# A change to a kernel

A Trainium2 kernel in raw Bass. Each change is traced through the code before it is run; then its result is given, and at the end why.

## The inputs

From the reference program:

~~~python
kernel_name = 'mk_sandwich_d1_jaxref_r4_96e569'
~~~

The reference program's inputs, by name, type and shape:

~~~text
L0_attn_hidden_states: float32 [16, 512, 512]
L0_attn_Wq: float32 [512, 512]
L0_attn_bq: float32 [512]
L0_attn_Wk: float32 [512, 512]
L0_attn_bk: float32 [512]
L0_attn_Wv: float32 [512, 512]
L0_attn_bv: float32 [512]
L0_attn_Wo: float32 [512, 512]
L0_attn_bo: float32 [512]
L0_ffn_gate_w: float32 [1408, 512]
L0_ffn_up_w: float32 [1408, 512]
L0_ffn_down_w: float32 [512, 1408]
L0_ffn_gate_s: float32 [1408]
L0_ffn_up_s: float32 [1408]
L0_ffn_down_s: float32 [512]
~~~

## The kernel

This version passes the check below. Parts that the changes do not touch are left out, as marked.

~~~python
from contextlib import ExitStack
import numpy as np
import concourse.bass as bass
from concourse import mybir
F32 = mybir.dt.float32
F16 = mybir.dt.float16
I32 = mybir.dt.int32
ALU = mybir.AluOpType
ACT = mybir.ActivationFunctionType
AX = mybir.AxisListType
RMAX = bass.bass_isa.ReduceOp.max
P = 128
NB, T, C = 16, 512, 512
H, DH = 32, 16
NT = T // P
NC = C // P
INTER = 1408
NI = INTER // P
EPS = 1e-5
EXPONENT_BITS = 0x7F800000
HG = 4
NG = H // HG
SLOT = 64
SHIFT_UNIT = 32768.0
NU = 2 * NT
def held(engine, value):
    return value if isinstance(value, int) else engine.to_reg(value)
def wait_if_any(engine, semaphore, value):
    if not isinstance(value, int) or value > 0:
        engine.wait_ge(semaphore, value)
def power_of_two_scales(dve, nc, link, largest_all, power, scale, unscale, reduced):
    dve.wait_ge(reduced, 1)
    link(nc.vector.tensor_scalar(power, largest_all, 2.0 ** -60, 2.0 ** 60, ALU.max, ALU.min))
    link(nc.vector.tensor_scalar(power.bitcast(I32), power.bitcast(I32), EXPONENT_BITS, None, ALU.bitwise_and))
    link(nc.vector.reciprocal(scale, power))
    link(nc.vector.tensor_scalar(scale, scale, 4.0, None, ALU.mult))
    link(nc.vector.tensor_scalar(unscale, power, 0.25, None, ALU.mult))
def attention_phase(nc, x, wT, bias, rope_cos, rope_sin, x1):
    ctx = ExitStack()
    with ctx:
        def sb(name, shape, dt=F32):
            return ctx.enter_context(nc.sbuf_tensor(name, shape, dt))
        def pb(name, shape, dt=F32):
            return ctx.enter_context(nc.psum_tensor(name, shape, dt))
        def sem(name):
            return ctx.enter_context(nc.semaphore(name))
        w_hi = sb("w_hi", [P, 4, NC, C], F16)
        w_lo = sb("w_lo", [P, 4, NC, C], F16)
        bias_sb = sb("bias_sb", [P, 4, C])
        cos_sb = sb("cos_sb", [P, NT, DH])
        sin_sb = sb("sin_sb", [P, NT, DH])
        ident = sb("ident", [P, P])
        ident16 = sb("ident16", [P, P], F16)
        causal = sb("causal", [P, T])
        neg_half = sb("neg_half", [P, NT])
        largest = sb("largest", [P, 8])
        largest_all = sb("largest_all", [P, 4])
        power = sb("power", [P, 4])
        scale = sb("scale", [P, 4])
        unscale = sb("unscale", [P, 4])
        exp_scale = sb("exp_scale", [P, 1])
        out_unscale = sb("out_unscale", [P, 1])
        xn = sb("xn", [P, NT, C])
        xr = sb("xr", [P, NT, C])
        xT_hi = sb("xT_hi", [P, NC, T], F16)
        xT_lo = sb("xT_lo", [P, NC, T], F16)
        aT_hi = sb("aT_hi", [P, NC, T], F16)
        aT_lo = sb("aT_lo", [P, NC, T], F16)
        qs = sb("qs", [P, NT, H, SLOT], F16)
        ks = sb("ks", [P, NT, H, SLOT], F16)
        vs = sb("vs", [P, NT, H, 32])
        biased = sb("biased", [P, 2, C])
        turned = sb("turned", [P, 2, C])
        roped = sb("roped", [P, 3, C])
        qT = sb("qT", [P, 2, 2, T], F16)
        qmT = sb("qmT", [P, 2, 2, T], F16)
        kTz = [sb(f"kTz{j}", [P, 3, 2, T], F16) for j in range(2)]
        probs = sb("probs", [P, NT, HG, T])
        row_max = sb("row_max", [P, 2, NT, HG])
        shift = sb("shift", [P, NT, HG])
        oT = sb("oT", [P, T])
        recip = sb("recip", [P, NT, HG])
        attn = sb("attn", [P, NT, C])
        stats = sb("stats", [P, NT, 6])
        mv = sb("mv", [P, NT, 2])
        var = sb("var", [P, NT])
        rstd = sb("rstd", [P, NT])
        stats1 = sb("stats1", [P, NT, 6])
        mv1 = sb("mv1", [P, NT, 2])
        var1 = sb("var1", [P, NT])
        rstd1 = sb("rstd1", [P, NT])
        ring = pb("ring", [P, 4, 512])
        narrow = pb("narrow", [P, 2, 512])
        av = pb("av", [P, T])
        turn = pb("turn", [P, T])
        turn16 = turn[:, :].bitcast(F16).rearrange("p (a t) -> p a t", a=2)
        weights_in = sem("weights_in")
        tables_in = sem("tables_in")
        consts = sem("consts")
        largest_ready = sem("largest_ready")
        largest_reduced = sem("largest_reduced")
        setup_step = sem("setup_step")
        setup_done = sem("setup_done")
        x_in = sem("x_in")
        xr_in = sem("xr_in")
        x1_out = sem("x1_out")
        var_ready = sem("var_ready")
        rstd_ready = sem("rstd_ready")
        ln1_step = sem("ln1_step")
        xn_ready = sem("xn_ready")
        narrow_full = sem("narrow_full")
        narrow_free = sem("narrow_free")
        xT_hi_done = sem("xT_hi_done")
        aT_hi_done = sem("aT_hi_done")
        k_and_q_biased = sem("k_and_q_biased")
        turned_done = sem("turned_done")
        roped_done = sem("roped_done")
        qk_hi = sem("qk_hi")
        qk_lo = sem("qk_lo")
        turn_full = sem("turn_full")
        turn_read_act = sem("turn_read_act")
        turn_read_dve = sem("turn_read_dve")
        shift_step = sem("shift_step")
        shift_ready = sem("shift_ready")
        v_full = sem("v_full")
        v_read = sem("v_read")
        st_full = sem("st_full")
        st_read = sem("st_read")
        masked = sem("masked")
        av_done = sem("av_done")
        oT_ready = sem("oT_ready")
        recip_done = sem("recip_done")
        out_full = sem("out_full")
        out_read = sem("out_read")
        out_step = sem("out_step")
        projected_normed = sem("projected_normed")
        var1_ready = sem("var1_ready")
        rstd1_ready = sem("rstd1_ready")
        x1_ready = sem("x1_ready")
        NS = NG * NU
        AHEAD = NU + 5
        START = -2 * NU
        FRONT = NC + 2 * NT
        FRONT_AT = NS - AHEAD
        FRONT_SLOTS = NS - FRONT_AT - 2
        N_NARROW = FRONT + 2 * NS
        V_AT = {START: [(0, c) for c in range(NC)]}
        V_AT |= {START + n - NC + 1: [divmod(n, NC)] for n in range(NC, NT * NC)}
        A_AT = {3 * NU + 2: 0, 5 * NU + 2: 1, 7 * NU + 2: 2}
        WEIGH_LAG = 6
        QT_OF_UNIT = (2, 2, 3, 3, 1, 1, 0, 0)
        def transposes_at(w):
            g, u = divmod(w, NU)
            out = []
            if w == START:
                out.append(("q", 0))
            if u == 1 and g + 2 < NG:
                out.append(("k", g + 2))
            if w in A_AT:
                out.append(("a", A_AT[w]))
            if u == 3 and g + 3 < NG:
                out.append(("q", g + 3))
            if u == 5 and 0 <= g + 1 < NG:
                out.append(("m", g + 1))
            if u == 7 and g >= 1:
                out.append(("o", g - 1))
            return out
        turn_uses = [use for w in range(START, NS) for use in transposes_at(w)] + [("o", NG - 1), ("a", NC - 1)]
        N_TURN = len(turn_uses)
        def read_by(kinds, use):
            return sum(kind in kinds for kind, _ in turn_uses[:use])
        BY_ACT, BY_DVE = read_by("qmk", N_TURN), read_by("koa", N_TURN)
        def weighed_at(w):
            n = (w - WEIGH_LAG) // 2
            return n if n >= 0 and w % 2 == 0 and n < NG * NT else None
        def unit_of_maximum(s):
            g, u = divmod(s, NU)
            return g, QT_OF_UNIT[u], u % 2
        block = ctx.enter_context(nc.Block())
        @block.sync
        def _(sp):
            for n in range(4):
                sp.dma_start(probs[:, n, :, :], wT[n]).then_inc(weights_in, 16)
            for n in range(4):
                sp.dma_start(bias_sb[:, n, :], bias[n]).then_inc(tables_in, 16)
            sp.dma_start(cos_sb[:, :, :], rope_cos).then_inc(tables_in, 16)
            sp.dma_start(sin_sb[:, :, :], rope_sin).then_inc(tables_in, 16)
            sp.dma_start(xn[:, :, :], x[0, :, :, :]).then_inc(x_in, 16)
            sp.dma_start(xr[:, :, :], x[0, :, :, :]).then_inc(xr_in, 16)
            def sequence(i, last):
                if not last:
                    sp.wait_ge(narrow_full, N_NARROW * i + NC)
                    sp.dma_start(xn[:, :, :], x[i + 1, :, :, :]).then_inc(x_in, 16)
                if not isinstance(i, int) or i > 0:
                    sp.wait_ge(x1_ready, i)
                    sp.dma_start(x1[i - 1, :, :, :], xr[:, :, :]).then_inc(x1_out, 16)
                    sp.wait_ge(x1_out, 16 * i)
                    sp.dma_start(xr[:, :, :], x[i, :, :, :]).then_inc(xr_in, 16)
            sequence(0, False)
            with sp.Fori(1, NB - 1) as i:
                sequence(i, False)
            sequence(NB - 1, True)
            sp.wait_ge(x1_ready, NB)
            sp.dma_start(x1[NB - 1, :, :, :], xr[:, :, :]).then_inc(x1_out, 16)
            sp.wait_ge(x1_out, 16 * NB)
        @block.gpsimd
        def _(pool):
            nc.gpsimd.memset(ident[:, :], 0.0).then_inc(consts, 1)
            nc.gpsimd.memset(ident16[:, :], 0.0).then_inc(consts, 1)
            nc.gpsimd.memset(causal[:, :], 0.0).then_inc(consts, 1)
            nc.gpsimd.memset(neg_half[:, :], -0.5).then_inc(consts, 1)
            pool.wait_ge(consts, 4)
            for m in (ident, ident16):
                nc.gpsimd.affine_select(out=m[:, :], in_=m[:, :], compare_op=ALU.not_equal, fill=1.0, base=0,
                                        pattern=[[-1, P]], channel_multiplier=1).then_inc(consts, 1)
            tri = causal[:, T - P:T]
            nc.gpsimd.affine_select(out=tri, in_=tri, compare_op=ALU.is_ge, fill=-1e38, base=0,
                                    pattern=[[-1, P]], channel_multiplier=1).then_inc(consts, 1)
            pool.wait_ge(largest_ready, 1)
            nc.gpsimd.partition_all_reduce(largest_all[:, :], largest[:, 0:4], P, RMAX).then_inc(largest_reduced, 1)
            def inverse_root(i, ready, v, out, done):
                pool.wait_ge(ready, i + 1)
                nc.gpsimd.tensor_tensor(out, v, neg_half[:, :], ALU.pow).then_inc(done, 1)
            def turn_pairs(i, n):
                t = n % NT
                pool.wait_ge(k_and_q_biased, 2 * NT * i + n + 1)
                a = biased[:, n % 2, :].rearrange("p (h d) -> p h d", h=H)
                o = turned[:, n % 2, :].rearrange("p (h d) -> p h d", h=H)
                s = sin_sb[:, t:t + 1, :]
                half = DH // 2
                nc.gpsimd.tensor_tensor(o[:, :, 0:half], a[:, :, half:DH],
                                        s[:, :, 0:half].broadcast_to([P, H, half]), ALU.mult)
                nc.gpsimd.tensor_tensor(o[:, :, half:DH], a[:, :, 0:half],
                                        s[:, :, half:DH].broadcast_to([P, H, half]), ALU.mult).then_inc(turned_done, 1)
            def mask(i, n):
                kt = n % NT
                exps_done = held(pool, NS * i + 2 * n + 2)
                pool.wait_ge(consts, 7)
                pool.wait_ge(st_read, exps_done)
                d = probs[:, kt, :, P * kt:P * kt + P]
                nc.gpsimd.affine_select(out=d, in_=d, compare_op=ALU.is_ge, fill=0.0, base=0,
                                        pattern=[[0, HG], [1, P]], channel_multiplier=-1).then_inc(masked, 1)
            def residual(i):
                pool.wait_ge(xr_in, 16 * (i + 1))
                for t in range(NT):
                    pool.wait_ge(projected_normed, NT * i + t + 1)
                    last = nc.gpsimd.tensor_tensor(xr[:, t, :], xr[:, t, :], attn[:, t, :], ALU.add)
                last.then_inc(x1_ready, 1)
            def sequence(i, last):
                if not isinstance(i, int) or i > 0:
                    inverse_root(i - 1, var1_ready, var1[:, :], rstd1[:, :], rstd1_ready)
                    residual(i - 1)
                for w in range(2, NS + 1):
                    if w % 2 == 0:
                        mask(i, w // 2 - 1)
                    if not last and w == FRONT_AT - 2:
                        inverse_root(i + 1, var_ready, var[:, :], rstd[:, :], rstd_ready)
                    n = w - FRONT_AT - NC - 1
                    if not last and 0 <= n < FRONT_SLOTS - NC:
                        turn_pairs(i + 1, n)
                if not last:
                    for n in range(FRONT_SLOTS - NC, 2 * NT):
                        turn_pairs(i + 1, n)
            inverse_root(0, var_ready, var[:, :], rstd[:, :], rstd_ready)
            for n in range(2 * NT):
                turn_pairs(0, n)
            sequence(0, False)
            with pool.Fori(1, NB - 1) as i:
                sequence(i, False)
            sequence(NB - 1, True)
            inverse_root(NB - 1, var1_ready, var1[:, :], rstd1[:, :], rstd1_ready)
            residual(NB - 1)
        @block.scalar
        def _(act):
            def high_of_x(i, c):
                act.wait_ge(narrow_full, N_NARROW * i + c + 1)
                nc.scalar.activation(xT_hi[:, c, :], narrow[:, c % 2, :], ACT.Copy).then_inc(xT_hi_done, 1)
            def high_of_k_or_q(i, n):
                t = n % NT
                act.wait_ge(roped_done, 2 * NT * i + n + 1)
                src = roped[:, n % 3, :].rearrange("p (h o d) -> p h o d", h=H, o=1).broadcast_to([P, H, 2, DH])
                dst = (ks if n < NT else qs)[:, t, :, :].rearrange("p h (s d) -> p h s d", d=DH)
                dst = dst[:, :, 0:2, :] if n < NT else dst[:, :, 0:3:2, :]
                nc.scalar.activation(dst, src, ACT.Copy).then_inc(qk_hi, 1)
            def front(i, f):
                if f < NC:
                    high_of_x(i, f)
                elif f >= NC + 2:
                    high_of_k_or_q(i, f - NC - 2)
            def high_of_attention(i, c):
                act.wait_ge(turn_full, N_TURN * i + turn_uses.index(("a", c)) + 1)
                nc.scalar.activation(aT_hi[:, c, :], turn[:, :], ACT.Copy).then_inc(aT_hi_done, 1)
            def read_transposed(i, kind, g):
                act.wait_ge(turn_full, N_TURN * i + turn_uses.index((kind, g)) + 1)
                if kind == "k":
                    dst, src = kTz[1][SLOT:P, g % 3, :, :], turn16[SLOT:P]
                else:
                    dst, src = (qT if kind == "q" else qmT)[:, g % 2, :, :], turn16
                nc.scalar.activation(dst, src, ACT.Copy).then_inc(turn_read_act, 1)
            def exponentials(i, w):
                g, u = divmod(w, NU)
                kt, pair = divmod(u, 2)
                if g > 0:
                    act.wait_ge(av_done, NG * NT * i + NT * (g - 1) + kt + 1)
                act.wait_ge(st_full, NS * i + w + 1)
                bank = 2 * (w % 2)
                nc.scalar.activation(probs[:, kt, 2 * pair:2 * pair + 2, P * kt:T], ring[:, bank:bank + 2, 0:T - P * kt],
                                     ACT.Exp, scale=exp_scale[:, 0:1]).then_inc(st_read, 1)
            def read_weighed(i, g):
                act.wait_ge(av_done, NG * NT * i + NT * (g + 1))
                nc.scalar.activation(oT[:, :], av[:, :], ACT.Copy).then_inc(oT_ready, 1)
            def sequence(i, last):
                for w in range(START, NS):
                    g, u = divmod(w, NU)
                    if u == 5 and g >= 1:
                        read_weighed(i, g - 1)
                    if w >= 0:
                        exponentials(i, w)
                    for kind, n in transposes_at(w):
                        if kind in "qmk":
                            read_transposed(i, kind, n)
                        elif kind == "a":
                            high_of_attention(i, n)
                    if not last and 0 <= w - FRONT_AT < FRONT_SLOTS:
                        front(i + 1, w - FRONT_AT)
                if not last:
                    front(i + 1, FRONT - 1)
                read_weighed(i, NG - 1)
                if not last:
                    front(i + 1, FRONT)
                high_of_attention(i, NC - 1)
                if not last:
                    front(i + 1, FRONT + 1)
            act.wait_ge(setup_done, 1)
            for f in range(FRONT + 2):
                front(0, f)
            with act.Fori(0, NB - 1) as i:
                sequence(i, False)
            sequence(NB - 1, True)
        @block.vector
        def _(dve):
            steps = [0]
            def setup(ins):
                steps[0] += 1
                ins.then_inc(setup_step, 1)
                dve.wait_ge(setup_step, steps[0])
            nc.vector.memset(qs[:, :, :, :], 0.0)
            nc.vector.memset(ks[:, :, :, :], 0.0)
            nc.vector.memset(vs[:, :, :, :], 0.0)
            nc.vector.memset(kTz[0][:, :, :, :], 0.0)
            setup(nc.vector.memset(kTz[1][:, :, :, :], 0.0))
            nc.vector.memset(ks[:, :, :, 3 * DH:3 * DH + 2], SHIFT_UNIT)
            setup(nc.vector.memset(vs[:, :, :, DH:DH + 1], 1.0))
            dve.wait_ge(weights_in, 64)
            dve.wait_ge(tables_in, 96)
            for n in range(4):
                nc.vector.tensor_reduce(largest[:, n:n + 1], probs[:, n, :, :], AX.XY, ALU.max,
                                        apply_absolute_value=True)
                last = nc.vector.tensor_reduce(largest[:, 4 + n:5 + n], bias_sb[:, n, :], AX.X, ALU.max,
                                               apply_absolute_value=True)
            setup(last)
            setup(nc.vector.tensor_scalar(largest[:, 4:8], largest[:, 4:8], 1.0 / C, None, ALU.mult))
            nc.vector.tensor_tensor(largest[:, 0:4], largest[:, 0:4], largest[:, 4:8], ALU.max).then_inc(largest_ready, 1)
            power_of_two_scales(dve, nc, setup, largest_all[:, :], power[:, :], scale[:, :],
                                unscale[:, :], largest_reduced)
            for n in range(3):
                nc.vector.tensor_scalar(bias_sb[:, n, :], bias_sb[:, n, :], scale[:, n:n + 1], None, ALU.mult)
            nc.vector.tensor_scalar(exp_scale[:, :], unscale[:, 0:1], unscale[:, 1:2], DH ** -0.5, ALU.mult, ALU.mult)
            nc.vector.tensor_scalar(out_unscale[:, :], unscale[:, 2:3], unscale[:, 3:4], None, ALU.mult)
            for n in range(4):
                last = nc.vector.tensor_scalar(w_hi[:, n, :, :], probs[:, n, :, :], scale[:, n:n + 1], None, ALU.mult)
            setup(last)
# ... lines 373 to 378 left out
            def await_step(step_semaphore, value, stats_next=False):
                done = held(dve, value)
                if stats_next:
                    dve.wait_ge(setup_done, 1)
                dve.wait_ge(step_semaphore, done)
            def statistics_of_x(i, t):
                arrived = held(dve, 16 * (i + 1))
                dve.wait_ge(setup_done, 1)
                dve.wait_ge(x_in, arrived)
                nc.vector.bn_stats(stats[:, t, :], xn[:, t, :]).then_inc(ln1_step, 1)
            def variance_of_x(i):
                await_step(ln1_step, (NT + 1) * i + NT, True)
                for t in range(NT):
                    last = nc.vector.bn_aggr(mv[:, t, :], stats[:, t, :])
                last.then_inc(ln1_step, 1)
            def shifted_variance_of_x(i):
                await_step(ln1_step, (NT + 1) * (i + 1))
                nc.vector.tensor_scalar(var[:, :], mv[:, :, 1], EPS, None, ALU.add).then_inc(var_ready, 1)
            def normalise_x(i):
                dve.wait_ge(rstd_ready, i + 1)
                for t in range(NT):
                    last = nc.vector.tensor_scalar(xn[:, t, :], xn[:, t, :], mv[:, t, 0:1], rstd[:, t:t + 1],
                                                   ALU.subtract, ALU.mult)
                last.then_inc(xn_ready, 1)
            def low_of_x(i, c):
                dve.wait_ge(xT_hi_done, NC * i + c + 1)
                nc.vector.tensor_tensor(xT_lo[:, c, :], narrow[:, c % 2, :], xT_hi[:, c, :],
                                        ALU.subtract).then_inc(narrow_free, 1)
            def low_of_attention(i, c):
                dve.wait_ge(aT_hi_done, NC * i + c + 1)
                nc.vector.tensor_tensor(aT_lo[:, c, :], turn[:, :], aT_hi[:, c, :],
                                        ALU.subtract).then_inc(turn_read_dve, 1)
            def bias_and_cosine(i, n):
                t, which = n % NT, 1 - n // NT
                wait_if_any(dve, turned_done, 2 * NT * i + n - 1)
                dve.wait_ge(narrow_full, N_NARROW * i + NC + n + 1)
                nc.vector.tensor_tensor(biased[:, n % 2, :], narrow[:, (NC + n) % 2, :], bias_sb[:, which, :],
                                        ALU.add).then_inc(narrow_free, 1)
                await_step(narrow_free, N_NARROW * i + NC + n + 1)
                r = roped[:, n % 3, :].rearrange("p (h d) -> p h d", h=H)
                nc.vector.tensor_tensor(r, biased[:, n % 2, :].rearrange("p (h d) -> p h d", h=H),
                                        cos_sb[:, t:t + 1, :].broadcast_to([P, H, DH]),
                                        ALU.mult).then_inc(k_and_q_biased, 1)
            def add_sine(i, n):
                dve.wait_ge(turned_done, 2 * NT * i + n + 1)
                nc.vector.tensor_tensor(roped[:, n % 3, :], roped[:, n % 3, :], turned[:, n % 2, :],
                                        ALU.add).then_inc(roped_done, 1)
            def low_of_k_or_q(i, n):
                t = n % NT
                dst, at = (ks, 2 * DH) if n < NT else (qs, DH)
                dve.wait_ge(qk_hi, 2 * NT * i + n + 1)
                nc.vector.tensor_tensor(dst[:, t, :, at:at + DH],
                                        roped[:, n % 3, :].rearrange("p (h d) -> p h d", h=H),
                                        dst[:, t, :, 0:DH], ALU.subtract).then_inc(qk_lo, 1)
            def front(i, f):
                n = f - NC
                if n < 0:
                    low_of_x(i, f)
                    return
                if n < 2 * NT:
                    bias_and_cosine(i, n)
                if n >= 2:
                    low_of_k_or_q(i, n - 2)
                if n == NT:
                    nc.vector.memset(qs[:, :, :, 3 * DH:3 * DH + 2], 0.0)
                if 1 <= n <= 2 * NT:
                    add_sine(i, n - 1)
            def bias_v(i, t):
                dve.wait_ge(v_full, NT * i + t + 1)
                nc.vector.tensor_tensor(vs[:, t, :, 0:DH], ring[:, t, :].rearrange("p (h d) -> p h d", h=H),
                                        bias_sb[:, 2, :].rearrange("p (h d) -> p h d", h=H),
                                        ALU.add).then_inc(v_read, 1)
            def read_k(i, g):
                dve.wait_ge(turn_full, N_TURN * i + turn_uses.index(("k", g)) + 1)
                nc.vector.tensor_copy(kTz[0][0:SLOT, g % 3, :, :], turn16[0:SLOT]).then_inc(turn_read_dve, 1)
            def maximum(i, s, j):
                g, qt, pair = unit_of_maximum(s)
                n = P * (qt + 1)
                filled = held(dve, N_NARROW * i + FRONT + 2 * s + j + 1)
                dve.wait_ge(consts, 7)
                dve.wait_ge(narrow_full, filled)
                nc.vector.tensor_tensor_reduce(
                    out=narrow[:, j, 0:n], in0=narrow[:, j, 0:n], in1=causal[:, T - n:T], scale=1.0,
                    scalar=-3e38, op0=ALU.add, op1=ALU.max,
                    accum_out=row_max[:, g % 2, qt, 2 * pair + j:2 * pair + j + 1]).then_inc(narrow_free, 1)
            def maxima_beside_q(i, g, part):
                m = qs[:, :, HG * g:HG * (g + 1), :]
                if part == 0:
                    await_step(narrow_free, N_NARROW * i + FRONT + 2 * NU * (g + 1))
                    nc.vector.tensor_scalar(shift[:, :, :], row_max[:, g % 2, :, :], -1.0 / SHIFT_UNIT, None,
                                            ALU.mult).then_inc(shift_step, 1)
                elif part == 1:
                    await_step(shift_step, 2 * NG * i + 2 * g + 1)
                    nc.vector.tensor_copy(m[:, :, :, 3 * DH], shift[:, :, :]).then_inc(shift_step, 1)
                else:
                    await_step(shift_step, 2 * NG * i + 2 * g + 2)
                    nc.vector.tensor_tensor(m[:, :, :, 3 * DH + 1], shift[:, :, :], m[:, :, :, 3 * DH],
                                            ALU.subtract).then_inc(shift_ready, 1)
            def reciprocal_of_sums(i, g):
                dve.wait_ge(turn_full, N_TURN * i + turn_uses.index(("o", g)) + 1)
                o = turn[:, :].rearrange("p (t h c) -> p t h c", t=NT, c=32)
                nc.vector.reciprocal(recip[:, :, :], o[:, :, :, DH]).then_inc(recip_done, 1)
            def divide_by_sums(i, g):
                await_step(recip_done, NG * i + g + 1)
                o = turn[:, :].rearrange("p (t h c) -> p t h c", t=NT, c=32)
                r = recip[:, :, :].rearrange("p t (h o) -> p t h o", o=1).broadcast_to([P, NT, HG, DH])
                dst = attn[:, :, HG * DH * g:HG * DH * (g + 1)].rearrange("p t (h d) -> p t h d", h=HG)
                nc.vector.tensor_tensor(dst, o[:, :, :, 0:DH], r, ALU.mult).then_inc(turn_read_dve, 1)
            def bias_of_projected(i, t):
                dve.wait_ge(out_full, NT * i + t + 1)
                nc.vector.scalar_tensor_tensor(attn[:, t, :], ring[:, t, :], out_unscale[:, 0:1],
                                               bias_sb[:, 3, :], ALU.mult, ALU.add).then_inc(out_read, 1)
            def statistics_of_projected(i, t):
                await_step(out_read, NT * i + t + 1, True)
                nc.vector.bn_stats(stats1[:, t, :], attn[:, t, :]).then_inc(out_step, 1)
            def variance_of_projected(i):
                await_step(out_step, (NT + 1) * i + NT, True)
                for t in range(NT):
                    last = nc.vector.bn_aggr(mv1[:, t, :], stats1[:, t, :])
                last.then_inc(out_step, 1)
            def shifted_variance_of_projected(i):
                await_step(out_step, (NT + 1) * (i + 1))
                nc.vector.tensor_scalar(var1[:, :], mv1[:, :, 1], EPS, None, ALU.add).then_inc(var1_ready, 1)
            def normalise_projected(i, t):
                if t == 0:
                    dve.wait_ge(rstd1_ready, i + 1)
                nc.vector.tensor_scalar(attn[:, t, :], attn[:, t, :], mv1[:, t, 0:1], rstd1[:, t:t + 1],
                                        ALU.subtract, ALU.mult).then_inc(projected_normed, 1)
            def end_of_projection(i, step):
                if 0 <= step < NT:
                    statistics_of_projected(i, step)
                elif step == NT:
                    variance_of_projected(i)
                elif step == NT + 1:
                    shifted_variance_of_projected(i)
                elif NT + 3 <= step < 2 * NT + 3:
                    normalise_projected(i, step - NT - 3)
            def sequence(i, last):
                for w in range(START, NS):
                    g, u = divmod(w, NU)
                    s = w + AHEAD
                    if 0 <= s < NS:
                        maximum(i, s, 0)
                    if s % NU == 0 and 0 < s <= NS:
                        maxima_beside_q(i, s // NU - 1, 0)
                    if s % NU == 1 and 1 < s <= NS + 1:
                        maxima_beside_q(i, s // NU - 1, 2)
                    if u == 0 and g >= 2:
                        reciprocal_of_sums(i, g - 2)
                    for t, c in V_AT.get(w - 1, []):
                        if c == NC - 1:
                            bias_v(i, t)
                    if 0 <= s < NS:
                        maximum(i, s, 1)
                    if s % NU == 0 and 0 < s <= NS:
                        maxima_beside_q(i, s // NU - 1, 1)
                    if u == 0 and g >= 2:
                        divide_by_sums(i, g - 2)
                    for kind, n in transposes_at(w):
                        if kind == "k":
                            read_k(i, n)
                        elif kind == "a":
                            low_of_attention(i, n)
                    if not isinstance(i, int) or i > 0:
                        end_of_projection(i - 1, w + NT)
                    if not last:
                        f = w - FRONT_AT
                        if -8 <= f < -4:
                            statistics_of_x(i + 1, f + 8)
                        if f == -4:
                            variance_of_x(i + 1)
                        if f == -3:
                            shifted_variance_of_x(i + 1)
                        if f == -1:
                            normalise_x(i + 1)
                        if 0 <= f < FRONT_SLOTS:
                            front(i + 1, f)
                reciprocal_of_sums(i, NG - 2)
                divide_by_sums(i, NG - 2)
                if not last:
                    front(i + 1, FRONT - 1)
                reciprocal_of_sums(i, NG - 1)
                divide_by_sums(i, NG - 1)
                if not last:
                    front(i + 1, FRONT)
                low_of_attention(i, NC - 1)
                if not last:
                    front(i + 1, FRONT + 1)
                for t in range(NT):
                    bias_of_projected(i, t)
            for t in range(NT):
                statistics_of_x(0, t)
            variance_of_x(0)
            shifted_variance_of_x(0)
            normalise_x(0)
            for f in range(FRONT + 2):
                front(0, f)
            sequence(0, False)
            with dve.Fori(1, NB - 1) as i:
                sequence(i, False)
            sequence(NB - 1, True)
            for step in range(2 * NT + 3):
                end_of_projection(NB - 1, step)
        @block.tensor
        def _(pe):
            def three_products(out, a_hi, a_lo, b_hi, b_lo, first, last):
                nc.tensor.matmul(out, a_hi, b_hi, start=first, stop=False)
                nc.tensor.matmul(out, a_hi, b_lo, start=False, stop=False)
                return nc.tensor.matmul(out, a_lo, b_hi, start=False, stop=last)
            def project(out, hi, lo, w, t, channel_tiles):
                for c in channel_tiles:
                    last = three_products(out, hi[:, c, P * t:P * (t + 1)], lo[:, c, P * t:P * (t + 1)],
                                          w_hi[:, w, c, :], w_lo[:, w, c, :], c == 0, c == NC - 1)
                return last
# ... lines 593 to 606 left out
            def transposed(i, kind, n):
                use = turn_uses.index((kind, n))
                if use == 0:
                    wait_if_any(pe, turn_read_dve, BY_DVE * i)
# ... lines 611 to 630 left out
                else:
                    pe.wait_ge(turn_read_dve,
                               BY_DVE * i + read_by("koa", turn_uses.index(("o", 2 * n + 1)) + 1))
                    for t in range(NT):
                        last = nc.tensor.transpose(turn[:, P * t:P * (t + 1)], attn[:, t, P * n:P * (n + 1)], ident[:, :])
                last.then_inc(turn_full, 1)
            def score(i, s, j):
                g, qt, pair = unit_of_maximum(s)
                if s % NU == 0 and j == 0:
                    placed = max(turn_uses.index(("q", g)), turn_uses.index(("k", g))) + 1
                    pe.wait_ge(turn_read_act, BY_ACT * i + read_by("qmk", placed))
                    pe.wait_ge(turn_read_dve, BY_DVE * i + read_by("koa", turn_uses.index(("k", g)) + 1))
                wait_if_any(pe, narrow_free, N_NARROW * i + FRONT + 2 * s + j - 1)
                nc.tensor.matmul(narrow[:, j, 0:P * (qt + 1)], qT[:, g % 2, pair, P * qt:P * (qt + 1)],
                                 kTz[j][:, g % 3, pair, 0:P * (qt + 1)], start=True, stop=True).then_inc(narrow_full, 1)
            def score_transposed(i, w):
                g, u = divmod(w, NU)
                kt, pair = divmod(u, 2)
                if u == 0:
                    pe.wait_ge(turn_read_act, BY_ACT * i + read_by("qmk", turn_uses.index(("m", g)) + 1))
                if w < 2:
                    pe.wait_ge(v_read, NT * i + 2 * w + 2)
# ... lines 653 to 659 left out
            def weigh(i, n):
                g, kt = divmod(n, NT)
                pe.wait_ge(masked, NG * NT * i + n + 1)
                if n == 0:
                    pe.wait_ge(v_read, NT * (i + 1))
                if kt == 0:
                    wait_if_any(pe, oT_ready, NG * i + g)
                for j in range(HG):
                    last = nc.tensor.matmul(av[32 * j:32 * j + 32, P * kt:T], vs[:, kt, HG * g + j, :],
                                            probs[:, kt, j, P * kt:T], start=kt == 0, stop=kt == NT - 1,
                                            tile_position=(0, 32 * j), skip_group_check=True)
                last.then_inc(av_done, 1)
            def sequence(i, last):
                for w in range(START, NS):
                    s = w + AHEAD
                    if 0 <= s < NS:
                        score(i, s, 0)
                    if w >= 0:
                        score_transposed(i, w)
                    if 0 <= s < NS:
                        score(i, s, 1)
                    if weighed_at(w) is not None:
                        weigh(i, weighed_at(w))
                    for kind, n in transposes_at(w):
                        transposed(i, kind, n)
                    for t, c in V_AT.get(w, []):
                        if c == 0:
                            wait_if_any(pe, out_read, NT * (i - 1) + t + 1)
                        done = project(ring[:, t, :], xT_hi, xT_lo, 2, t, (c,))
                        if c == NC - 1:
                            done.then_inc(v_full, 1)
                    if not last and 0 <= w - FRONT_AT < FRONT_SLOTS:
                        front(i + 1, w - FRONT_AT)
                def project_out(tokens, channel_tiles):
                    for t in tokens:
                        last = project(ring[:, t, :], aT_hi, aT_lo, 3, t, channel_tiles)
                        if NC - 1 in channel_tiles:
                            last.then_inc(out_full, 1)
                early = range(NC - 1)
                weigh(i, NG * NT - 3)
                if not last:
                    front(i + 1, FRONT - 1)
                weigh(i, NG * NT - 2)
                weigh(i, NG * NT - 1)
                pe.wait_ge(st_read, NS * (i + 1))
                pe.wait_ge(turn_read_dve, BY_DVE * i + read_by("koa", turn_uses.index(("a", NC - 2)) + 1))
                project_out((0, 1), early)
                transposed(i, "o", NG - 1)
                project_out((2,), early)
                transposed(i, "a", NC - 1)
                project_out((3,), early)
                pe.wait_ge(turn_read_dve, BY_DVE * (i + 1))
                project_out(range(NT), range(NC - 1, NC))
# ... lines 713 to 720 left out
def ffn_phase(nc, x1, gateT, upT, downT, gate_s, up_s, down_s, out):
    ctx = ExitStack()
    with ctx:
        def sb(name, shape, dt=F32):
            return ctx.enter_context(nc.sbuf_tensor(name, shape, dt))
        def pb(name, shape, dt=F32):
            return ctx.enter_context(nc.psum_tensor(name, shape, dt))
        def sem(name):
            return ctx.enter_context(nc.semaphore(name))
# ... lines 730 to 750 left out
        xn = sb("f_xn", [P, NT, C])
        xr = sb("f_xr", [P, NT, C])
        xT_hi = sb("f_xT_hi", [P, NC, T], F16)
        xT_lo = sb("f_xT_lo", [P, NC, T], F16)
# ... lines 755 to 776 left out
        x_in = sem("f_x_in")
        xr_in = sem("f_xr_in")
        out_done = sem("out_done")
        var_ready = sem("f_var_ready")
# ... lines 781 to 800 left out
        def _(sp):
            for r, w in zip(raw, (gateT, upT, downT)):
                sp.dma_start(r[:, :, :], w).then_inc(weights_in, 16)
            sp.dma_start(scales[:, 0, :], gate_s).then_inc(tables_in, 16)
            sp.dma_start(scales[:, 1, :], up_s).then_inc(tables_in, 16)
            sp.dma_start(down_row[:, :], down_s).then_inc(tables_in, 16)
            sp.dma_start(xn[:, :, :], x1[0, :, :, :]).then_inc(x_in, 16)
            def sequence(i, last):
                wait_if_any(sp, out_ready, i)
                if not isinstance(i, int) or i > 0:
                    sp.dma_start(out[i - 1, :, :, :], xr[:, :, :]).then_inc(out_done, 16)
                wait_if_any(sp, out_done, 16 * i)
                sp.dma_start(xr[:, :, :], x1[i, :, :, :]).then_inc(xr_in, 16)
                if not last:
                    sp.wait_ge(xT_full, NC * (i + 1))
                    sp.dma_start(xn[:, :, :], x1[i + 1, :, :, :]).then_inc(x_in, 16)
            sequence(0, False)
            with sp.Fori(1, NB - 1) as i:
                sequence(i, False)
            sequence(NB - 1, True)
            sp.wait_ge(out_ready, NB)
            sp.dma_start(out[NB - 1, :, :, :], xr[:, :, :]).then_inc(out_done, 16)
            sp.wait_ge(out_done, 16 * NB)
        @block.gpsimd
        def _(pool):
            nc.gpsimd.memset(ident[:, :], 0.0).then_inc(consts, 1)
            nc.gpsimd.memset(neg_half[:, :], -0.5).then_inc(consts, 1)
            pool.wait_ge(consts, 2)
            nc.gpsimd.affine_select(out=ident[:, :], in_=ident[:, :], compare_op=ALU.not_equal, fill=1.0, base=0,
                                    pattern=[[-1, P]], channel_multiplier=1).then_inc(consts, 1)
            pool.wait_ge(largest_ready, 1)
            nc.gpsimd.partition_all_reduce(largest_all[:, 0:5], largest[:, 0:5], P, RMAX).then_inc(largest_reduced, 1)
            pool.wait_ge(largest_ready, 2)
            nc.gpsimd.partition_all_reduce(rest_all[:, :], rest[:, 0:1], P, RMAX).then_inc(largest_reduced, 1)
            def inverse_root(i, ready, v, out, done):
                pool.wait_ge(ready, i + 1)
                nc.gpsimd.tensor_tensor(out, v, neg_half[:, :], ALU.pow).then_inc(done, 1)
            inverse_root(0, var_ready, var[:, :], rstd[:, :], rstd_ready)
            inverse_root(1, var_ready, var[:, :], rstd[:, :], rstd_ready)
            with pool.Fori(1, NB - 1) as i:
                inverse_root(i - 1, var1_ready, var1[:, :], rstd1[:, :], rstd1_ready)
                inverse_root(i + 1, var_ready, var[:, :], rstd[:, :], rstd_ready)
            for i in (NB - 2, NB - 1):
                inverse_root(i, var1_ready, var1[:, :], rstd1[:, :], rstd1_ready)
        @block.scalar
        def _(act):
            def sequence(i):
                for c in range(NC):
                    act.wait_ge(xT_full, NC * i + c + 1)
                    nc.scalar.activation(xT_hi[:, c, :], gu[:, c, :], ACT.Copy).then_inc(hiT_done, 1)
                def gate(b):
                    act.wait_ge(gate_full, NI * i + b + 1)
                    wait_if_any(act, hidden_done, NI * i + b - 1)
                    nc.scalar.activation(silu[:, b % 2, :], gu[:, 2 * (b % 2), :], ACT.Silu,
                                         scale=gate_scale[:, b:b + 1]).then_inc(silu_done, 1)
                gate(0)
                for b in range(NI):
                    if b + 1 < NI:
                        gate(b + 1)
                    wait_if_any(act, down_step, NI * i + b - 2)
                    act.wait_ge(hidden_done, NI * i + b + 1)
                    nc.scalar.activation(hid_hi[:, b % 3, :], hidden[:, b % 2, :], ACT.Copy).then_inc(hid_hi_done, 1)
            act.wait_ge(setup_done, 1)
            sequence(0)
            with act.Fori(1, NB) as i:
                sequence(i)
        @block.vector
        def _(dve):
            steps = [0]
            def setup(ins):
                steps[0] += 1
                ins.then_inc(setup_step, 1)
                dve.wait_ge(setup_step, steps[0])
# ... lines 874 to 911 left out
            def ln2(k):
                def step(ins, stats_next=False):
                    step.n += 1
                    ins.then_inc(ln_step, 1)
                    done = held(dve, 2 * k + step.n)
                    if stats_next:
                        dve.wait_ge(setup_done, 1)
                    dve.wait_ge(ln_step, done)
# ... lines 920 to 926 left out
                step(last)
                nc.vector.tensor_scalar(var[:, :], mv[:, :, 1], EPS, None, ALU.add).then_inc(var_ready, 1)
                dve.wait_ge(rstd_ready, k + 1)
                for t in range(NT):
# ... lines 931 to 933 left out
            def finish(i):
                def step(ins, stats_next=False):
                    step.n += 1
                    ins.then_inc(end_step, 1)
                    done = held(dve, 3 * i + step.n)
                    if stats_next:
                        dve.wait_ge(setup_done, 1)
                    dve.wait_ge(end_step, done)
# ... lines 942 to 951 left out
                step(last)
                nc.vector.tensor_scalar(var1[:, :], mv1[:, :, 1], EPS, None, ALU.add).then_inc(var1_ready, 1)
                dve.wait_ge(rstd1_ready, i + 1)
                for t in range(NT):
                    last = nc.vector.tensor_scalar(y[:, t, :], y[:, t, :], mv1[:, t, 0:1], rstd1[:, t:t + 1],
                                                   ALU.subtract, ALU.mult)
                step(last)
                dve.wait_ge(xr_in, 16 * i + 16)
                nc.vector.tensor_tensor(xr[:, :, :], xr[:, :, :], y[:, :, :], ALU.add).then_inc(out_ready, 1)
            def sequence(i, last_sequence):
                for c in range(NC):
                    dve.wait_ge(hiT_done, NC * i + c + 1)
                    nc.vector.tensor_tensor(xT_lo[:, c, :], gu[:, c, :], xT_hi[:, c, :], ALU.subtract).then_inc(loT_done, 1)
                def product(b):
                    wait_if_any(dve, hid_hi_done, NI * i + b - 1)
                    wait_if_any(dve, hid_lo_done, NI * i + b - 1)
                    dve.wait_ge(up_full, NI * i + b + 1)
                    dve.wait_ge(silu_done, NI * i + b + 1)
                    nc.vector.scalar_tensor_tensor(hidden[:, b % 2, :], gu[:, 2 * (b % 2) + 1, :], up_scale[:, b:b + 1],
                                                   silu[:, b % 2, :], ALU.mult, ALU.mult).then_inc(hidden_done, 1)
                if not isinstance(i, int) or i > 0:
                    finish(i - 1)
                product(0)
                for b in range(NI):
                    if b + 1 < NI:
                        product(b + 1)
                    wait_if_any(dve, down_step, NI * i + b - 2)
                    dve.wait_ge(hid_hi_done, NI * i + b + 1)
                    nc.vector.tensor_tensor(hid_lo[:, b % 3, :], hidden[:, b % 2, :], hid_hi[:, b % 3, :],
                                            ALU.subtract).then_inc(hid_lo_done, 1)
                    if b == 4 and not last_sequence:
                        ln2(i + 1)
            ln2(0)
# ... lines 985 to 990 left out
        def _(pe):
            def sequence(i, with_rest):
                pe.wait_ge(xn_ready, i + 1)
                wait_if_any(pe, hidden_done, NI * i)
                for c in range(NC):
                    for t in range(NT):
                        last = nc.tensor.transpose(gu[:, c, P * t:P * (t + 1)], xn[:, t, P * c:P * (c + 1)], ident[:, :])
                    last.then_inc(xT_full, 1)
                def inner(hi, lo, b, bank):
                    cols = slice(P * b, P * (b + 1))
                    for c in range(NC):
                        nc.tensor.matmul(gu[:, bank, :], hi[:, c, cols], xT_hi[:, c, :], start=c == 0, stop=False)
                        end = c == NC - 1
                        last = nc.tensor.matmul(gu[:, bank, :], hi[:, c, cols], xT_lo[:, c, :], start=False,
                                                stop=end and not with_rest)
                        if with_rest:
                            last = nc.tensor.matmul(gu[:, bank, :], lo[:, c, cols], xT_hi[:, c, :], start=False, stop=end)
                    return last
                def project_down(b):
                    pe.wait_ge(hid_lo_done, NI * i + b + 1)
                    if b == 0:
                        wait_if_any(pe, down_read, NT * i)
                    for t in range(NT):
                        rows = slice(P * t, P * (t + 1))
                        nc.tensor.matmul(down[:, t, :], hid_hi[:, b % 3, rows], down_hi[:, b, :], start=b == 0, stop=False)
                        if with_rest:
                            nc.tensor.matmul(down[:, t, :], hid_hi[:, b % 3, rows], down_lo[:, b, :], start=False,
                                             stop=False)
                        last = nc.tensor.matmul(down[:, t, :], hid_lo[:, b % 3, rows], down_hi[:, b, :], start=False,
                                                stop=b == NI - 1)
                    last.then_inc(down_step, 1)
                pe.wait_ge(loT_done, NC * (i + 1))
                for b in range(NI):
                    wait_if_any(pe, hidden_done, NI * i + b - 1)
                    inner(gate_hi, gate_lo, b, 2 * (b % 2)).then_inc(gate_full, 1)
                    inner(up_hi, up_lo, b, 2 * (b % 2) + 1).then_inc(up_full, 1)
                    if b >= 2:
                        project_down(b - 2)
                project_down(NI - 2)
                project_down(NI - 1)
            pe.wait_ge(setup_done, 1)
            pe.wait_ge(consts, 3)
            any_rest = pe.alloc_register("any_rest")
            pe.reg_load(any_rest, has_rest[0:1, 0:1].bitcast(I32))
            with pe.If_ne(any_rest, 0):
                sequence(0, True)
                with pe.Fori(1, NB) as i:
                    sequence(i, True)
            with pe.Else():
                sequence(0, False)
                with pe.Fori(1, NB) as i:
                    sequence(i, False)
def rope_tables():
    frame, gamma = 144, 0.5
    theta = (np.float32(10000.0) ** (-np.arange(0, DH, 2, dtype=np.float32) / np.float32(DH))).astype(np.float32)
    tok = np.arange(T)
    temporal = np.floor((tok // frame).astype(np.float32) * gamma).astype(np.int32)
    angle = (tok.astype(np.float32)[:, None] * theta).astype(np.float64)
    angle += (temporal.astype(np.float32)[:, None] * theta).astype(np.float64)
    cos = np.concatenate([np.cos(angle), np.cos(angle)], 1).astype(np.float32)
    sin = np.concatenate([-np.sin(angle), np.sin(angle)], 1).astype(np.float32)
    return [np.ascontiguousarray(a.reshape(NT, P, DH).transpose(1, 0, 2)) for a in (cos, sin)]
def by_partition(a, tiles):
    return np.ascontiguousarray(a.reshape(tiles, P, -1).transpose(1, 0, 2))
def kernel(**inputs):
# ... lines 1056 to 1070 left out
    ap = {n: nc.dram_tensor(n, a.shape, mybir.dt.from_np(a.dtype), kind="ExternalInput").ap() for n, a in arrays.items()}
    x1 = nc.dram_tensor("x1", (NB, P, NT, C), F32, kind="Internal").ap()
    out = nc.dram_tensor("out", (NB, P, NT, C), F32, kind="ExternalOutput").ap()
# ... lines 1074 to 1079 left out
~~~

## The check

Each version is built for the chip and then run in the instruction-level simulator with its race detector on. The run must end, and the outputs must be finite and agree with the reference within bounds. A version can fail by a data race, a semaphore race, a deadlock, NaN or inf, wrong values, a read of memory that it has not written, or a refusal by the build. The simulator fills memory that was never written with NaN and refuses most reads of bytes that still belong to an earlier tile.

## Change 1, to the kernel above

~~~diff
--- before.py
+++ after.py
@@ -146,6 +146,7 @@
         N_NARROW = FRONT + 2 * NS
         V_AT = {START: [(0, c) for c in range(NC)]}
         V_AT |= {START + n - NC + 1: [divmod(n, NC)] for n in range(NC, NT * NC)}
+        RESIDUAL_AT = (5, 7, 9, 11)
         A_AT = {3 * NU + 2: 0, 5 * NU + 2: 1, 7 * NU + 2: 2}
         WEIGH_LAG = 6
         QT_OF_UNIT = (2, 2, 3, 3, 1, 1, 0, 0)
@@ -240,17 +241,19 @@
                 d = probs[:, kt, :, P * kt:P * kt + P]
                 nc.gpsimd.affine_select(out=d, in_=d, compare_op=ALU.is_ge, fill=0.0, base=0,
                                         pattern=[[0, HG], [1, P]], channel_multiplier=-1).then_inc(masked, 1)
-            def residual(i):
-                pool.wait_ge(xr_in, 16 * (i + 1))
-                for t in range(NT):
-                    pool.wait_ge(projected_normed, NT * i + t + 1)
-                    last = nc.gpsimd.tensor_tensor(xr[:, t, :], xr[:, t, :], attn[:, t, :], ALU.add)
-                last.then_inc(x1_ready, 1)
+            def residual(i, t):
+                if t == 0:
+                    pool.wait_ge(xr_in, 16 * (i + 1))
+                pool.wait_ge(projected_normed, NT * i + t + 1)
+                added = nc.gpsimd.tensor_tensor(xr[:, t, :], xr[:, t, :], attn[:, t, :], ALU.add)
+                if t == NT - 1:
+                    added.then_inc(x1_ready, 1)
             def sequence(i, last):
                 if not isinstance(i, int) or i > 0:
                     inverse_root(i - 1, var1_ready, var1[:, :], rstd1[:, :], rstd1_ready)
-                    residual(i - 1)
                 for w in range(2, NS + 1):
+                    if (not isinstance(i, int) or i > 0) and w in RESIDUAL_AT:
+                        residual(i - 1, RESIDUAL_AT.index(w))
                     if w % 2 == 0:
                         mask(i, w // 2 - 1)
                     if not last and w == FRONT_AT - 2:
@@ -269,7 +272,8 @@
                 sequence(i, False)
             sequence(NB - 1, True)
             inverse_root(NB - 1, var1_ready, var1[:, :], rstd1[:, :], rstd1_ready)
-            residual(NB - 1)
+            for t in range(NT):
+                residual(NB - 1, t)
         @block.scalar
         def _(act):
             def high_of_x(i, c):
~~~

### Trace

1. Hunks in order.
 - Hunk 1 adds `RESIDUAL_AT = (5, 7, 9, 11)`, a list of Pool loop positions `w`.
 - Hunk 2 splits `residual(i)` into `residual(i, t)`. It touches `xr`, `attn`, and waits on `xr_in` (t = 0) and `projected_normed` (every t). `x1_ready` is incremented at t = 3. The call leaves the head of `sequence` and enters the loop `for w in range(2, NS + 1)`, ahead of `mask` at the same `w`.
 - Hunk 3 runs the last sequence's four residuals in a loop after the final `inverse_root`.

2. Constants: NT = 4, NG = 8, NU = 8, NS = 64, AHEAD = 13, START = -16, FRONT_AT = 51, WEIGH_LAG = 6.

3. New Pool order for i = 1: `inverse_root(0, ...)`, then w=2 mask 0, w=4 mask 1, w=5 residual t0, w=6 mask 2, w=7 t1, w=8 mask 3, w=9 t2, w=10 mask 4, w=11 t3, w=12 mask 5. The old order put all four residuals before mask 0.

4. Can Pool now block for ever? `residual(0, t)` waits `projected_normed >= t + 1`. Vector calls `end_of_projection(i - 1, w + NT)`, so steps 7 to 10 (the normalisations) fall at w = 3, 4, 5, 6. Before w = 6 Vector needs maxima up to s = 19 (PE w = 6), and PE by then has met `weigh(1, 0)` only at the end of w = 6, after both scores. `weigh` 0 needs mask 0, which precedes every residual. Mask 1 needs the exponentials of w = 2 and 3, which need no later mask in group 0. The printed waits form no cycle.

5. Semaphore counts: `x1_ready` rises once per sequence, at t = 3. Sync waits `x1_ready >= i` before storing `xr`, then waits `x1_out` and reloads `xr` with `xr_in`. Pool waits 16·(i+1) at t = 0 of sequence i. The four adds are on Pool, on disjoint `xr[:, t, :]`. Each core handles its own partitions in program order. GPSIMD cores may drift apart, but each core's later share follows its earlier one, and the old function also placed the increment on the fourth add only. The values agree with the old ones at i = 0, middle and 15.

6. Operands: `tensor_tensor` on Pool with SBUF operands, the same as before. No space is added.

7. `attn` is the other buffer read by the moved instruction. Who overwrites `attn` next? `divide_by_sums(i, g)` writes `attn[:, :, HG * DH * g:HG * DH * (g + 1)]`, all four t. The first is g = 0, columns 0 to 63, in Vector's slot w = 16 (`if u == 0 and g >= 2`, g - 2 = 0). `residual(i - 1, 3)` reads `attn[:, 3, :]`, columns 0 to 511. Overlap: `attn[:, 3, 0:64]`. Is the read ordered before the write?

8. No wait names the residual directly: Vector does not wait on `x1_ready`. The only waiter on `x1_ready` is Sync, which leads to `x1_out` and `xr_in`; `xr_in` is waited for by Pool alone. So any order must run through `masked`, waited for by `weigh`: `pe.wait_ge(masked, NG * NT * i + n + 1)`.

9. Follow `weigh`: `weighed_at(w)` gives n = (w-6)//2 at even w: PE w=6 n0, 8 n1, 10 n2, 12 n3, 14 n4, 16 n5. At PE w=15, `transposes_at` gives `("o", 0)` (u = 7, g = 1). Its increment of `turn_full` therefore follows the wait of weigh 4, `masked >= 32i + 5`, that is, mask 4.

10. Mask 4 sits at Pool w = 10. Residuals t0, t1, t2 (w = 5, 7, 9) precede it, so their reads of `attn` are before the `turn_full` that `reciprocal_of_sums(i, 0)` awaits. They are covered by the same kind of chain as in the old order. Residual t3 at w = 11 comes after mask 4; the first mask after it is mask 5 at w = 12, awaited by weigh 5 at PE w = 16.

11. Could Vector still depend on weigh 5 before the divide? In slot w = 16 Vector runs `maximum(i, 29, 0)`, the reciprocal, `maximum(i, 29, 1)`, then the divide. `maximum` waits for `narrow_full` from `score(i, 29, 0)` and `score(i, 29, 1)`. PE at w = 16 issues score j=0, `score_transposed`, score j=1, and only then `weigh(i, 5)`. Both scores precede the wait for mask 5, so that path brings only mask 4.

12. Scalar as a bridge: its slot w = 16 waits `av_done` at g - 1 = 1, kt = 0, count 32i + 5, which is weigh 4. Earlier ones wait for less; `read_weighed(i, 0)` at w = 13 waits for four. `turn_read_act` and `st_read` therefore bring nothing from mask 5 to PE's transpose. The Pool increments `turned_done` and `rstd_ready` belong to later slots near w = 49 and beyond; `rstd1_ready` comes before the residuals. None carries t3 to Vector's w = 16.

13. Parts of `transposed` and `score_transposed` are left out. Their unseen waits are not guessed at; the printed order still places PE w = 15 before weigh 5, and the printed waits give no wait on residual t3.

14. The old order for comparison: residual t3 was ahead of mask 0, so weigh 0 to 3, `av_done`, `oT_ready` and `turn_full` carried it. The move past mask 4 drops exactly the last quarter from that chain. The page on architecture in the Trainium skill says engines run in parallel and synchronise only through semaphores, so the usual lead of Pool's w = 11 over Vector's w = 16 is timing, not order.

15. Other accesses to `attn`: `bias_of_projected(i, t)` comes at the end of the sequence, behind all masks, so it is covered. `normalise_projected` writes before the read, through `projected_normed`. In the last hunk no later divide follows.

16. Forecast: the first fault expected is at i = 1, Pool's read of `attn[:, 3, 0:64]` in `residual(0, 3)` against Vector's write in `divide_by_sums(1, 0)`, with nothing printed to order them. Values would likely be right on the usual timing; the race detector should report it.

Verdict before the run: it fails with a data race (chance of passing: 9 in 100).

### Result

The version failed with a data race.

~~~text
RaceCondition: Single-core race (core 0)
WRITE(attn) without proper synchronization with prior op READ(attn) which is Pool instruction #91, but this WRITE is only synchronized with Pool instructions through #90.
Prior Instruction I-330 :  PL TensorTensor wait:S[projected_normed]>=R[Pool_tmp_327] out=[dt.float32@xr_set+1536:[[2048, 128], [1, 512]]] in=[dt.float32@xr_set+1536:[[2048, 128], [1, 512]], dt.float32@attn_set+1536:[[2048, 128], [1, 512]]] op=AluOpType.add  update:S[x1_ready]++1
Current Instruction I-2675 : DVE TensorTensor wait:S[recip_done]>=R[DVE_tmp_2672] out=[dt.float32@attn_set:[[2048, 128], [512, 4], [1, 64]]] in=[dt.float32@turn_set:[[512, 128], [32, 16], [1, 16]], dt.float32@recip_set:[[16, 128], [1, 16], [0, 16]]] op=AluOpType.mult  update:S[turn_read_dve]++1
  F
~~~

## Trying a fix

Steps 7 to 14 found this. Pool #91 is `residual(i - 1, 3)`, reading `attn`; I-2675 is the write in `divide_by_sums(i, 0)`. "Through #90" stops at mask 4. The position 11 in `RESIDUAL_AT` is the fault: the fourth residual must precede that mask.

~~~diff
--- before.py
+++ after.py
@@ -147,5 +147,5 @@
         V_AT = {START: [(0, c) for c in range(NC)]}
         V_AT |= {START + n - NC + 1: [divmod(n, NC)] for n in range(NC, NT * NC)}
-        RESIDUAL_AT = (5, 7, 9, 11)
+        RESIDUAL_AT = (5, 7, 9, 10)
         A_AT = {3 * NU + 2: 0, 5 * NU + 2: 1, 7 * NU + 2: 2}
         WEIGH_LAG = 6
~~~

At w = 10 the residual is issued before `mask(i, 4)`, so `masked`, weigh 4, `turn_full` and the reciprocal carry its read to the divide. The new risk is a cycle: mask 4 now waits for `projected_normed` from Vector w = 6, which needs PE scores of w = 6, while PE first needs mask 4 at w = 14. Counts and space stay the same. Left-out waits leave a small doubt. Chance of passing: 93 in 100.

The patched version passed the check.

In the run with `RESIDUAL_AT = (5, 7, 9, 10)` no race or deadlock was reported; the patched version was not run on a chip. The patch cures the fault, keeps the spreading, and gives up one position of delay for the fourth add. "must precede that mask" in the cause is too strong: Vector could instead wait on `x1_ready` before the g = 0 write in `divide_by_sums`.

## Why change 1 failed

The rule, from the Trainium skill's architecture page, is that engines synchronise only through semaphores. In the passing kernel `residual(i - 1)` stood before mask 0, so weighing and `turn_full` carried its reads. Results on a chip could be wrong: if Pool lags, the add can read the next sequence's attention values in place of normalised ones.

The trace in hindsight. The forecast was right. Steps 9 to 11 decided it and hold. The message settles the doubt of step 13 about the left-out parts of `transposed` and `score_transposed`: they supply no order for this pair. It also fits step 10, where the adds of t0 to t2 are covered by mask 4. The patched version ran to the end with the first three residual positions unchanged and the fourth one earlier, which agrees with step 4's finding of no cycle but does not test position 11 itself.

To carry over. When a read is moved later on one engine past increments that other engines wait for, find the next overwrite of each buffer it reads and check that the last increment its chain needs still follows the moved read, or that another wait puts the overwrite after that read. Here the buffer was `attn`, not only the output `xr`.
